# A change to a kernel

A Trainium2 kernel in raw Bass. Each change is traced through the code before it is run; then its result is given, and at the end why.

## The inputs

From the reference program:

~~~python
kernel_name = 'mk_gnn_ffn_d4_gnn_r8_e359c9'
~~~

The reference program's inputs, by name, type and shape:

~~~text
x: float32 [1250, 1024]
src: int32 [20000]
dst: int32 [20000]
edge_type_8: int32 [20000]
edge_weight: float32 [20000]
L0_gnn_rms_w: float32 [1024]
L0_gnn_W_down: float32 [1024, 256]
L0_gnn_Wl: float32 [256, 256]
L0_gnn_Wr: float32 [256, 256]
L0_gnn_att: float32 [4, 64]
L0_gnn_W_up: float32 [256, 1024]
L0_ffn_W_in: float32 [1024, 512]
L0_ffn_b_in: float32 [512]
L0_ffn_W_out: float32 [512, 1024]
L0_ffn_b_out: float32 [1024]
L1_gnn_weight: float32 [8, 1024, 1024]
L1_gnn_root: float32 [1024, 1024]
L1_gnn_bias: float32 [1024]
L1_gnn_w_gate: float32 [2048, 1024]
L1_gnn_b_gate: float32 [1024]
L1_ffn_ternary_weight: int32 [1024, 1024]
L1_ffn_bias: float32 [1024]
L1_ffn_act_scale: float32 []
L2_gnn_W: float32 [1024, 1024]
L2_gnn_a: float32 [1, 2048]
L2_ffn_clip_x: float32 [1]
L2_ffn_clip_down: float32 [1]
L2_ffn_w_gate: float32 [352, 1024]
L2_ffn_w_up: float32 [352, 1024]
L2_ffn_w_down: float32 [1024, 352]
L3_gnn_wenc: float32 [500, 1024]
L3_gnn_benc: float32 [500]
L3_gnn_wdec: float32 [1024, 500]
L3_gnn_bdec: float32 [1024]
L3_gnn_conv_weight: float32 [500, 500]
L3_gnn_lin_weight: float32 [500, 500]
L3_ffn_w1: float32 [8, 1024, 512]
L3_ffn_b1: float32 [8, 512]
L3_ffn_w2: float32 [8, 512, 1024]
L3_ffn_b2: float32 [8, 1024]
L3_ffn_wr: float32 [1024, 8]
L3_ffn_br: float32 [8]
~~~

## The kernel

This version passes the check below. Parts that the changes do not touch are left out, as marked.

~~~python
from contextlib import ExitStack
from types import SimpleNamespace
import concourse.bass as bass
from concourse import mybir
F32 = mybir.dt.float32
BF16 = mybir.dt.bfloat16
I32 = mybir.dt.int32
ALU = mybir.AluOpType
ACT = mybir.ActivationFunctionType
AX = mybir.AxisListType
RMAX = bass.bass_isa.ReduceOp.max
N = 1250
R = 125
T = N // R
D = 1024
KC = D // 128
E = 20000
EP = E // R
SLOT = 128
LANES = 4
NT = -(-((E + T * (SLOT - 1)) // SLOT) // LANES) * LANES
# ... lines 22 to 26 left out
ds = bass.ds
SRC, DST, YROW, CROW, LOC, WGT, TYP, REC = 0, 1, 2, 3, 4, 5, 6, 8
def semaphore(nc, st, name, pool_dma=False):
# ... lines 30 to 37 left out
def lanes(nc, st, name, n=2, pool_dma=False):
    return [semaphore(nc, st, f"{name}{u}", pool_dma) for u in range(n)]
def load_matrix(dst, src, chunk):
    return dst, src.rearrange("(c p) n -> p c n", p=chunk)
def make_constants(nc, K, edge_inputs):
    with ExitStack() as st:
        sem = lambda n: semaphore(nc, st, n)
        ones_set, consts_set = sem("ones_set"), sem("consts_set")
        with nc.Block() as block:
            @block.sync
            def _(sp):
                for dst, src in edge_inputs:
                    sp.dma_start(dst, src).then_inc(K.edges_in, 16)
                sp.dma_start(K.X[:, :, :], K.x_dram.rearrange("(t p) d -> p t d", p=R)).then_inc(K.x_in, 16)
                sp.wait_ge(K.x_in, 16)
            @block.vector
            def _(dve):
                dve.memset(K.ones[:, :], 1.0).then_inc(ones_set, 1)
                dve.wait_ge(consts_set, 3)
                dve.tensor_copy(K.identb[:, :], K.ident[:, :])
                for h in range(4):
                    dve.tensor_copy(K.ident4b[:, h, :], K.ident[:, :])
            @block.gpsimd
            def _(pool):
                pool.wait_ge(ones_set, 1)
                pool.affine_select(out=K.ident[:, :], in_=K.ones[:, :], compare_op=ALU.is_equal, fill=0.0,
                                   base=0, pattern=[[-1, 128]], channel_multiplier=1).then_inc(consts_set, 1)
                pool.affine_select(out=K.upper[:, :], in_=K.ones[:, :], compare_op=ALU.is_gt, fill=0.0,
                                   base=0, pattern=[[1, 128]], channel_multiplier=-1).then_inc(consts_set, 1)
                pool.iota(K.count[:, :], pattern=[[1, NT]], base=0, channel_multiplier=0,
                          allow_small_or_imprecise_dtypes=True).then_inc(consts_set, 1)
def sort_edges(nc, K, key, records, tile_node, table, name):
    with ExitStack() as st:
        sb = lambda n, s, d=F32: st.enter_context(nc.sbuf_tensor(f"{name}_{n}", s, d))
        sem = lambda n: semaphore(nc, st, f"{name}_{n}")
# ... lines 73 to 86 left out
        totals_set, ranks_ready, pos_ready = sem("totals_set"), sem("ranks_ready"), sem("pos_ready")
        blank_set, table_blank, loaded, sending = sem("blank_set"), sem("table_blank"), sem("loaded"), sem("sending")
# ... lines 89 to 92 left out
        with nc.Block() as block:
            @block.vector
            def _(dve):
# ... lines 96 to 161 left out
                dve.scalar_tensor_tensor(out=pay[:, :, REC:REC + 1], in0=pos[:, :].unsqueeze(2), scalar=float(NT),
# ... lines 163 to 177 left out
            def _(pe):
                pe.wait_ge(totals_set, 1)
                pe.matmul(ps[0:R, 0, 0:T], K.upper[0:R, 0:R], total[:, :], start=True, stop=True)
                pe.matmul(ps[:, 1, 0:T], K.ones[0:R, :], total[:, :], start=True, stop=True).then_inc(ranks_ready, 1)
            @block.gpsimd
            def _(pool):
                pool.wait_ge(table_blank, 16)
                with pool.Fori(0, EP // LANES) as i:
                    for u in range(LANES):
                        pool.wait_ge(lane_full[u], i + 1)
                        pool.sem_inc(sending, 1)
                        pool.indirect_dma_start(table[:, :], bass.IndirectOffsetOnAxis(ap=lane[:, u, REC:REC + 1], axis=0),
                                                lane[:, u, 0:REC], None).then_inc(lane_sent[u], 16)
            @block.sync
            def _(sp):
                sp.wait_ge(blank_set, 1)
                sp.dma_start(table.rearrange("(p t) c -> p (t c)", p=SLOT), blank[:, :, :].rearrange("p t c -> p (t c)")
                             ).then_inc(table_blank, 16)
                sp.wait_ge(table_blank, 16)
                for u in range(LANES):
                    sp.wait_ge(lane_sent[u], 16 * (EP // LANES))
# ... lines 199 to 216 stand in the diff
        stats = sb("stats", [R, T, 2, 6])
        mv = sb("mv", [R, T, 2])
        var = sb("var", [R, T])
# ... lines 220 to 225 stand in the diff
        rms_var, rms_in = sem("rms_var"), sem("rms_in")
        rows_full, turned, emptied = (lanes(nc, st, f"{name}_{n}") for n in ("rows_full", "turned", "emptied"))
        with nc.Block() as block:
            @block.sync
            def _(sp):
                if rms is not None:
                    with nc.allow_non_contiguous_dma(reason="one column per chunk"):
                        sp.dma_start(rms_w[:, :], rms.rearrange("(c p) -> p c", p=128)).then_inc(rms_in, 16)
                for dst, src, s in prefetch:
                    sp.dma_start(dst, src).then_inc(s, 16)
                if rms is not None:
                    sp.wait_ge(rms_in, 16)
            @block.vector
            def _(dve):
                dve.wait_ge(K.x_in, 16)
                with dve.Fori(0, T) as t:
                    x = K.X[:, ds(t, 1), :].rearrange("p a d -> p (a d)")
                    for h in range(2):
                        dve.bn_stats(stats[:, ds(t, 1), h, :].rearrange("p a d -> p (a d)"), x[:, 512 * h:512 * (h + 1)])
                dve.drain()
# ... lines 246 to 257 stand in the diff
                    dve.tensor_tensor(rms_sd[:, :], rms_sd[:, :], mv[:, :, 1:2].rearrange("p t a -> p (t a)"), ALU.mult)
                    dve.drain()
                    dve.tensor_scalar(rms_sd[:, :], rms_sd[:, :], 1e-6, None, ALU.add).then_inc(rms_var, 1)
# ... lines 261 to 276 stand in the diff
                    for u in range(2):
                        pe.wait_ge(emptied[u], i)
                        pe.wait_ge(rows_full[u], i + 1)
                        for k in range(KC):
                            last = pe.transpose(ps[u][:, k // 4, (k % 4) * R:(k % 4 + 1) * R],
                                                rows[:, u, 128 * k:128 * (k + 1)], K.ident[0:R, 0:R])
                        last.then_inc(turned[u], 1)
            @block.scalar
            def _(act):
                act.wait_ge(var_ready, 1)
                act.activation(sd[:, :], var[:, :], ACT.Sqrt).then_inc(sd_ready, 1)
                if rms is not None:
                    act.wait_ge(rms_in, 16)
                    act.wait_ge(rms_var, 1)
                    act.activation(root[:, :], rms_sd[:, :], ACT.Sqrt).then_inc(sd_ready, 1)
                with act.Fori(0, T // 2) as i:
                    for u in range(2):
                        act.wait_ge(turned[u], i + 1)
                        if rms is None:
                            for h in range(2):
                                last = act.activation(XT[:, 4 * h:4 * h + 4, ds((i * 2 + u) * R, R)],
                                                      ps[u][:, h, 0:4 * R].rearrange("p (c r) -> p c r", c=4), ACT.Copy)
                        else:
                            for k in range(KC):
                                last = act.activation(XT[:, k, ds((i * 2 + u) * R, R)],
                                                      ps[u][:, k // 4, (k % 4) * R:(k % 4 + 1) * R], ACT.Copy,
                                                      scale=rms_w[:, k:k + 1])
                        last.then_inc(emptied[u], 1)
def rows_product(nc, name, lhs, weights, width, consume, loaded=(), out_width=0, tables=(), fetch=None, prefetch=()):
    with ExitStack() as st:
        sb = lambda n, s, d=F32: st.enter_context(nc.sbuf_tensor(f"{name}_{n}", s, d))
# ... lines 308 to 312 left out
        rows_in = sb("rows_in", [R, 2, fetch.shape[1]]) if fetch is not None else None
# ... lines 314 to 318 left out
            def _(act):
                with act.Fori(0, T // 2) as i:
                    for u in range(2):
                        act.wait_ge(multiplied[u], i)
                        for n, a in enumerate(lhs):
                            last = act.activation(left[n][:, u, :, :], a[:, :, ds((i * 2 + u) * R, R)], ACT.Copy)
                        last.then_inc(left_full[u], 1)
# ... lines 326 to 341 left out
            def _(dve):
                with dve.Fori(0, T // 2) as i:
                    for u in range(2):
                        dve.drain()
                        if tables:
                            dve.wait_ge(stored[u], i * (16 * len(tables)))
                        if fetch is not None:
                            dve.wait_ge(fetched[u], (i + 1) * 16)
                        dve.wait_ge(multiplied[u], i + 1)
                        consume(dve, i * 2 + u, u, ps[u], out, rows_in).then_inc(consumed[u], 1)
# ... lines 352 to 373 left out
def columns_product(nc, name, XTs, weights, chunk, n_chunks, finish, loaded=(), prefetch=(), cols=COLS):
    with ExitStack() as st:
        sem = lambda n: semaphore(nc, st, f"{name}_{n}")
        ps = [st.enter_context(nc.psum_tensor(f"{name}_ps{u}", [128, 512], F32)) for u in range(4)]
        multiplied, finished = sem("multiplied"), sem("finished")
# ... lines 379 to 393 left out
            def _(act):
                for j, (m, (c0, c1)) in enumerate(parts):
                    act.wait_ge(multiplied, j + 1)
                    finish(act, m, c0, c1, ps[j % 4][0:chunk, 0:c1 - c0]).then_inc(finished, 1)
            @block.sync
            def _(sp):
                for dst, src, s in prefetch:
                    sp.dma_start(dst, src).then_inc(s, 16)
def turn_matrices(nc, K, name, jobs, loaded=()):
    with ExitStack() as st:
        sem = lambda n: semaphore(nc, st, f"{name}_{n}")
        dt = jobs[0][0].dtype
        ps = [st.enter_context(nc.psum_tensor(f"{name}_ps{u}", [128, 512], dt)) for u in range(4)]
        turned, copied = sem("turned"), sem("copied")
# ... lines 408 to 410 left out
        with nc.Block() as block:
            @block.tensor
            def _(pe):
                for s, v in loaded:
                    pe.wait_ge(s, v)
                for j, (src, dst, cp, c, b) in enumerate(parts):
# ... lines 417 to 422 left out
                    last.then_inc(turned, 1)
            @block.vector
            def _(dve):
                for j, (src, dst, cp, c, b) in enumerate(parts):
                    rp, nb = src.shape[0], min(4, src.shape[1] - b)
                    dve.wait_ge(turned, j + 1)
                    dve.tensor_copy(dst[:, c, b * rp:(b + nb) * rp], ps[j % 4][0:cp, 0:nb * rp]).then_inc(copied, 1)
def edge_pass(nc, K, name, records, tile_node, gathers, prepare, build, products, absorb, width,
              middle=None, setup=None):
    with ExitStack() as st:
        sem = lambda n: semaphore(nc, st, f"{name}_{n}")
# ... lines 434 to 437 left out
        fetching, indexed = sem("fetching"), lanes(nc, st, f"{name}_indexed", LANES)
# ... lines 439 to 497 left out
                def _(act):
                    with act.Fori(0, STEPS) as i:
                        for u in range(LANES):
                            act.wait_ge(prepared[u], i + 1)
                            middle(act, i * LANES + u, u).then_inc(middled[u], 1)
            @block.tensor
            def _(pe):
                with pe.Fori(0, STEPS) as i:
                    for u in range(LANES):
                        pe.wait_ge(absorbed[u % 2], i * 2 + u // 2)
                        pe.wait_ge(built[u], i + 1)
                        pe.wait_ge(gathered[u], (i + 1) * (16 * n_cols))
                        products(pe, u, ps[u % 2]).then_inc(multiplied[u], 1)
def turn_rows(nc, K, name, produce, cp, chunks, dst):
    with ExitStack() as st:
        rows = st.enter_context(nc.sbuf_tensor(f"{name}_rows", [R, 2, cp * chunks], F32))
        ps = [st.enter_context(nc.psum_tensor(f"{name}_ps{u}", [128, 2, 512], F32)) for u in range(2)]
        rows_full, turned, emptied = (lanes(nc, st, f"{name}_{n}") for n in ("rows_full", "turned", "emptied"))
        with nc.Block() as block:
            @block.vector
            def _(dve):
                with dve.Fori(0, T // 2) as i:
                    for u in range(2):
                        dve.wait_ge(turned[u], i)
                        produce(dve, i * 2 + u, rows[:, u, :]).then_inc(rows_full[u], 1)
            @block.tensor
            def _(pe):
                with pe.Fori(0, T // 2) as i:
                    for u in range(2):
                        pe.wait_ge(emptied[u], i)
                        pe.wait_ge(rows_full[u], i + 1)
                        for k in range(chunks):
                            last = pe.transpose(ps[u][0:cp, k // 4, (k % 4) * R:(k % 4 + 1) * R],
                                                rows[:, u, cp * k:cp * (k + 1)], K.ident[0:R, 0:R])
                        last.then_inc(turned[u], 1)
            @block.scalar
            def _(act):
                with act.Fori(0, T // 2) as i:
                    for u in range(2):
                        act.wait_ge(turned[u], i + 1)
                        for h in range(0, chunks, 4):
                            n = min(4, chunks - h)
                            last = act.activation(dst[:, h:h + n, ds((i * 2 + u) * R, R)],
                                                  ps[u][0:cp, h // 4, 0:n * R].rearrange("p (c r) -> p c r", c=n),
                                                  ACT.Copy)
                        last.then_inc(emptied[u], 1)
def largest(nc, K, name, src, out):
    with ExitStack() as st:
        part = st.enter_context(nc.sbuf_tensor(f"{name}_part", [128, 1], F32))
        reduced, shared = (semaphore(nc, st, f"{name}_{n}") for n in ("reduced", "shared"))
        p = src.shape[0]
        with nc.Block() as block:
            @block.vector
            def _(dve):
                dve.memset(part[:, :], 0.0)
                dve.drain()
                dve.tensor_reduce(part[0:p, :], src.rearrange("p c n -> p (c n)"), AX.X, ALU.max,
                                  apply_absolute_value=True).then_inc(reduced, 1)
            @block.gpsimd
            def _(pool):
                pool.wait_ge(reduced, 1)
                pool.partition_all_reduce(out[:, :], part[:, :], 128, RMAX).then_inc(shared, 1)
def quantize(nc, K, name, src, scale, whole, low=None, limits=None):
    p, C, n = src.shape
    with ExitStack() as st:
        a = st.enter_context(nc.sbuf_tensor(f"{name}_a", [p, 2, n], F32))
        q = st.enter_context(nc.sbuf_tensor(f"{name}_q", [p, 2, n], F32))
        with nc.Block() as block:
            @block.vector
            def _(dve):
                for c in range(C):
# ... lines 569 to 574 left out
                    elif low is None:
                        dve.tensor_scalar(whole[:, c, :], a[:, c % 2, :], ROUND, None, ALU.subtract)
                    else:
                        dve.tensor_scalar(q[:, c % 2, :], a[:, c % 2, :], ROUND, None, ALU.subtract)
# ... lines 579 to 581 left out
                        dve.tensor_scalar(whole[:, c, :], a[:, c % 2, :], ROUND, 256.0, ALU.subtract, ALU.mult)
                        dve.drain()
                        dve.tensor_tensor(low[:, c, :], q[:, c % 2, :], whole[:, c, :], ALU.subtract)
# ... lines 585 to 588 left out
        def _(dve):
            body(dve)
# ... lines 591 to 593 left out
        def _(act):
            body(act)
def transfers(nc, moves, name):
    with ExitStack() as st:
        moved = semaphore(nc, st, f"{name}_moved")
        with nc.Block() as block:
            @block.sync
            def _(sp):
                for dst, src in moves:
                    sp.dma_start(dst, src).then_inc(moved, 16)
                sp.wait_ge(moved, 16 * len(moves))
def add_to_x(K):
    def consume(dve, t, u, product, out, rows):
        x = K.X[:, ds(t, 1), :].rearrange("p a d -> p (a d)")
        return dve.tensor_tensor(x, x, product[:, 0:D], ALU.add)
# ... lines 609 to 643 stand in the diff
    dve.drain()
    if floor is not None:
        dve.tensor_scalar(amax, amax, floor, None, ALU.max)
        dve.drain()
    if temps is not None:
        divide(dve, 127.0, amax, inverse, temps)
    else:
        dve.reciprocal(inverse, amax)
# ... lines 652 to 654 left out
    for c in range(C):
        dve.tensor_scalar(work[:, c, :], src[:, c, :], inverse[:, c:c + 1], ROUND, ALU.mult, ALU.add)
    dve.drain()
    for c in range(C):
        dve.tensor_scalar(work[:, c, :], work[:, c, :], ROUND, None, ALU.subtract)
    dve.drain()
def attention_layer(nc, K, I):
    HID, H = 256, 4
    HD = HID // H
    with ExitStack() as st:
        sb = lambda n, s, d=F32: st.enter_context(nc.sbuf_tensor(f"l0_{n}", s, d))
        sem = lambda n: semaphore(nc, st, f"l0_{n}")
        weights_in = sem("weights_in")
# ... lines 668 to 676 left out
        xl, xr, m_table = K.scratch("xl", [N, HID]), K.scratch("xr", [N, HID]), K.scratch("m_table", [N, H])
        with ExitStack() as s2:
            XT = s2.enter_context(nc.sbuf_tensor("l0_XT", [128, KC, N], F32))
            hT = s2.enter_context(nc.sbuf_tensor("l0_hT", [128, 2, N], F32))
            w_down = s2.enter_context(nc.sbuf_tensor("l0_w_down", [128, KC, HID], F32))
            half = lambda w: w.rearrange("(c p) n -> p c n", p=128)
# ... lines 683 to 697 left out
        with ExitStack() as s2:
            sb2 = lambda n, s, d=F32: s2.enter_context(nc.sbuf_tensor(f"l0_{n}", s, d))
            g_l, g_r = sb2("g_l", [SLOT, LANES, HID]), sb2("g_r", [SLOT, LANES, HID])
            work = sb2("work", [SLOT, LANES, HID])
            spread = sb2("spread", [SLOT, LANES, H, SLOT])
            outside = sb2("outside", [SLOT, LANES, R], BF16)
            top = sb2("top", [R, H])
# ... lines 705 to 739 left out
        with ExitStack() as s2:
            sb2 = lambda n, s, d=F32: s2.enter_context(nc.sbuf_tensor(f"l0w_{n}", s, d))
            m_edge, whole, rest = (sb2(n, [SLOT, NT, H]) for n in ("m_edge", "whole", "rest"))
# ... lines 743 to 752 left out
        with ExitStack() as s2:
            sb2 = lambda n, s, d=F32: s2.enter_context(nc.sbuf_tensor(f"l0b_{n}", s, d))
# ... lines 755 to 854 left out
def gather_all(nc, name, records, table, col, dst):
    w = dst.shape[2]
    with ExitStack() as st:
        index = st.enter_context(nc.sbuf_tensor(f"{name}_index", [SLOT, LANES, 4], I32))
        rows = st.enter_context(nc.sbuf_tensor(f"{name}_rows", [SLOT, LANES, w], F32))
# ... lines 860 to 862 left out
        with nc.Block() as block:
            @block.gpsimd
            def _(pool):
                with pool.Fori(0, NT // LANES) as i:
                    for u in range(LANES):
# ... lines 868 to 872 left out
                        pool.indirect_dma_start(rows[:, u, :], None, table,
# ... lines 874 to 876 left out
            def _(dve):
                with dve.Fori(0, NT // LANES) as i:
                    for u in range(LANES):
                        dve.wait_ge(gathered[u], (i + 1) * 16)
                        dve.tensor_copy(flat(dst[:, ds(i * LANES + u, 1), :]), rows[:, u, :]).then_inc(kept[u], 1)
def quantized_ffn(nc, K, I):
    F = 512
    with ExitStack() as st:
        sb = lambda n, s, d=F32: st.enter_context(nc.sbuf_tensor(f"f0_{n}", s, d))
        weights_in = semaphore(nc, st, "f0_weights_in")
        w_q = sb("w_q", [128, KC, F], BF16)
        col_max = sb("col_max", [128, F])
        col_scale = sb("col_scale", [128, 4])
        b_in = sb("b_in", [128, 4])
        x_max, x_scale, h_scale = sb("x_max", [128, 1]), sb("x_scale", [128, 1]), sb("h_scale", [128, 1])
        h_max = sb("h_max", [128, 1])
        hT = sb("hT", [128, 4, N])
        temps = sb("temps", [128, 6, 4])
        wide_temps = hT[:, :, :].rearrange("p c n -> p (c n)")
        def scale_16(amax, scale, back):
            def body(dve):
                dve.tensor_scalar(amax[:, :], amax[:, :], 1e-8, None, ALU.max)
                dve.drain()
                divide(dve, 32767.0, amax[:, :], scale[:, :], [temps[:, n, 0:1] for n in range(6)])
                dve.tensor_scalar(amax[:, :], amax[:, :], back, None, ALU.mult)
            return body
        with ExitStack() as s2:
            sb2 = lambda n, s, d=F32: s2.enter_context(nc.sbuf_tensor(f"f0_{n}", s, d))
# ... lines 905 to 915 stand in the diff
                @block.vector
                def _(dve):
                    dve.wait_ge(weights_in, 16)
                    dve.tensor_reduce(part[:, :], w_in[:, :, :].rearrange("p c n -> p n c"), AX.X, ALU.max,
                                      apply_absolute_value=True).then_inc(reduced, 1)
                    dve.wait_ge(shared, 1)
                    dve.tensor_scalar(col_max[:, :], col_max[:, :], 1e-8, None, ALU.max)
                    dve.drain()
                    dve.nop().then_inc(quantized, 1)
                    divide(dve, 127.0, col_max[:, :], inverse[:, :], [wide_temps[:, n * F:(n + 1) * F] for n in range(6)])
# ... lines 926 to 928 left out
                    for c in range(KC):
                        dve.tensor_scalar(w_q[:, c, :], w_in[:, c, :], ROUND, ROUND, ALU.add, ALU.subtract)
                    dve.wait_ge(quantized, 2)
                    dve.tensor_scalar(col_scale[:, :], ps[:, 0:4], x_max[:, :], 1.0 / 127, ALU.mult, ALU.mult)
                @block.gpsimd
                def _(pool):
                    pool.wait_ge(reduced, 1)
                    pool.partition_all_reduce(col_max[:, :], part[:, :], 128, RMAX).then_inc(shared, 1)
                @block.tensor
                def _(pe):
                    pe.wait_ge(quantized, 1)
                    for m in range(4):
                        last = pe.matmul(ps[:, m:m + 1], col_max[0:1, 128 * m:128 * (m + 1)], K.ones[0:1, 0:1],
# ... lines 942 to 950 stand in the diff
        with ExitStack() as s2:
            v, square, num, den = (s2.enter_context(nc.sbuf_tensor(f"f0_{n}", [128, N], F32))
# ... lines 953 to 960 stand in the diff
        h_q = sb("h_q", [128, 4, N])
        transfers(nc, [(w_out[:, :, :], I.L0_ffn_W_out.rearrange("(c p) n -> p c n", p=128)),
                       (b_out[:, :], I.L0_ffn_b_out.unsqueeze(0).broadcast_to([R, D]))], "f0_w")
        largest(nc, K, "f0_hmax", hT[:, :, :], h_max)
        on_vector(nc, scale_16(h_max, h_scale, 1.0 / 32767))
        quantize(nc, K, "f0_qh", hT[:, :, :], h_scale, h_q[:, :, :])
        def quantize_w(dve):
            quantize_rows(dve, w_out[:, :, :], row_max[:, :], w_out[:, :, :], inverse[:, :], floor=1e-8,
                          temps=[temps[:, n, 0:4] for n in range(6)])
# ... lines 970 to 976 stand in the diff
            dve.drain()
            return dve.tensor_tensor(x, x, b_out[:, :], ALU.add)
        rows_product(nc, "f0_down", [h_q[:, :, :]], [w_out[:, :, :]], D, consume)
def relational_layer(nc, K, I):
    M = NR + 2
    with ExitStack() as st:
        Y = K.scratch("Y", [M * N, D])
        with ExitStack() as s2:
            XT = s2.enter_context(nc.sbuf_tensor("l1_XT", [128, KC, N], F32))
# ... lines 986 to 991 left out
            normalize(nc, K, XT, "l1_norm", prefetch=[
# ... lines 993 to 995 left out
            H = T // 2
            with nc.Block() as block:
                @block.sync
                def _(sp):
                    def store(r, v):
                        with sp.Fori(0, H) as i:
                            for u in range(2):
                                sp.wait_ge(copied[u], (r * 2 + v) * H + i + 1)
                                sp.wait_ge(K.edges_in, 64)
                                sp.dma_start(Y[ds((r * 2 + v) * N + (i * 2 + u) * R, R), :], out[:, u, :]
# ... lines 1006 to 1022 left out
                def _(act):
                    with act.Fori(0, M) as r:
                        with act.Fori(0, H) as i:
                            for u in range(2):
                                act.wait_ge(multiplied[u], r * H + i)
                                act.activation(left[:, u, :, :], XT[:, :, ds((i * 2 + u) * R, R)], ACT.Copy
                                               ).then_inc(left_full[u], 1)
# ... lines 1030 to 1047 left out
                def _(dve):
                    with dve.Fori(0, M) as r:
                        with dve.Fori(0, H) as i:
                            for u in range(2):
                                dve.wait_ge(stored[u], (r * H + i) * 16)
                                dve.wait_ge(multiplied[u], r * H + i + 1)
                                dve.tensor_copy(out[:, u, :], ps[u][:, :]).then_inc(copied[u], 1)
# ... lines 1055 to 1089 left out
        with nc.sbuf_tensor("l1_xn", [R, D], F32) as xn, nc.sbuf_tensor("l1_z", [R, D], F32) as z:
# ... lines 1091 to 1103 left out
def ternary_ffn(nc, K, I):
    with ExitStack() as st:
        sb = lambda n, s, d=F32: st.enter_context(nc.sbuf_tensor(f"f1_{n}", s, d))
# ... lines 1107 to 1109 left out
        scale, inverse = sb("scale", [128, 1]), sb("inverse", [128, 1])
        q = sb("q", [128, KC, N], BF16)
        with ExitStack() as s2:
            sb2 = lambda n, s, d=F32: s2.enter_context(nc.sbuf_tensor(f"f1_{n}", s, d))
            XT = sb2("XT", [128, KC, N])
# ... lines 1115 to 1135 left out
def graph_attention_layer(nc, K, I):
    with ExitStack() as st:
        sb = lambda n, s, d=F32: st.enter_context(nc.sbuf_tensor(f"l2_{n}", s, d))
# ... lines 1139 to 1141 left out
        with ExitStack() as s2:
            sb2 = lambda n, s, d=F32: s2.enter_context(nc.sbuf_tensor(f"l2_{n}", s, d))
            XT, w, a = sb2("XT", [128, KC, N]), sb2("w", [128, KC, D]), sb2("a", [R, 2 * D])
# ... lines 1145 to 1161 left out
        with ExitStack() as s2:
            sb2 = lambda n, s, d=F32: s2.enter_context(nc.sbuf_tensor(f"l2_{n}", s, d))
# ... lines 1164 to 1186 left out
        low = sb("low", [R, T, D])
        inv = sb("inv", [R, T])
        def divide(dve):
            dve.tensor_scalar(inv[:, :], flat(acc[:, :, D + 1:D + 2]), 1e-5, None, ALU.add)
            dve.drain()
            dve.reciprocal(inv[:, :], inv[:, :])
            dve.drain()
            for t in range(T):
                dve.tensor_scalar(low[:, t, :], acc[:, t, 0:D], inv[:, t:t + 1], 0.0, ALU.mult, ALU.min)
                dve.tensor_scalar(acc[:, t, 0:D], acc[:, t, 0:D], inv[:, t:t + 1], 0.0, ALU.mult, ALU.max)
# ... lines 1197 to 1204 left out
def gated_ffn(nc, K, I):
    F, FP = 352, 88
    FC = F // FP
    with ExitStack() as st:
        sb = lambda n, s, d=F32: st.enter_context(nc.sbuf_tensor(f"f2_{n}", s, d))
# ... lines 1210 to 1214 left out
        x_max, h_max = sb("x_max", [128, 1]), sb("h_max", [128, 1])
        inverse = sb("inverse", [128, 2])
        down_scale = sb("down_scale", [R, D])
        gate, up = sb("gate", [FP, FC, N]), sb("up", [FP, FC, N])
        m_table = K.scratch("f2_m", [D, 1])
        with ExitStack() as s2:
            sb2 = lambda n, s, d=F32: s2.enter_context(nc.sbuf_tensor(f"f2_{n}", s, d))
            w_g, w_u, w_d = sb2("w_g", [FP, FC, D]), sb2("w_u", [FP, FC, D]), sb2("w_d", [128, KC, F])
            q_g, q_u, q_d = (sb2("q_g", [FP, FC, D], BF16), sb2("q_u", [FP, FC, D], BF16), sb2("q_d", [128, KC, F], BF16))
            inv = sb2("inv", [128, KC])
            transfers(nc, [(w_g[:, :, :], I.L2_ffn_w_gate.rearrange("(c p) n -> p c n", p=FP)),
# ... lines 1226 to 1240 left out
            with nc.allow_non_contiguous_dma(reason="a column of scales per chunk"):
                transfers(nc, [(m_table.rearrange("(c p) a -> p (c a)", p=128), m_d[:, :])], "f2_m")
            transfers(nc, [(down_scale[:, :], m_table.rearrange("d a -> a d").broadcast_to([R, D]))], "f2_s")
        def scale_8(amax, clip, inverse):
            def body(dve):
                dve.tensor_scalar(amax[:, :], amax[:, :], clip, 1.0 / 127, ALU.mult, ALU.mult)
                dve.drain()
                dve.reciprocal(inverse, amax[:, :])
            return body
# ... lines 1250 to 1257 stand in the diff
                dve.tensor_scalar(m_g[:, :], m_g[:, :], x_max[0:FP, :], None, ALU.mult)
                dve.tensor_scalar(m_u[:, :], m_u[:, :], x_max[0:FP, :], None, ALU.mult)
            on_vector(nc, scales)
            columns_product(nc, "f2_gate", [q[:, :, :]], [w_gT[:, :, :]], FP, FC,
                            lambda act, m, c0, c1, p: act.activation(gate[:, m, c0:c1], p, ACT.Silu, scale=m_g[:, m:m + 1]))
            columns_product(nc, "f2_up", [q[:, :, :]], [w_uT[:, :, :]], FP, FC,
                            lambda act, m, c0, c1, p: act.activation(up[:, m, c0:c1], p, ACT.Copy, scale=m_u[:, m:m + 1]))
        on_vector(nc, lambda dve: dve.tensor_tensor(gate[:, :, :], gate[:, :, :], up[:, :, :], ALU.mult))
        largest(nc, K, "f2_hmax", gate[:, :, :], h_max)
        on_vector(nc, scale_8(h_max, clips[:, 1:2], inverse[:, 1:2]))
        h_q = sb("h_q", [FP, FC, N], BF16)
        quantize(nc, K, "f2_qh", gate[:, :, :], inverse[:, 1:2], h_q[:, :, :], limits=(-128.0, 127.0))
        with nc.sbuf_tensor("f2_y", [R, D], F32) as y:
            def consume(dve, t, u, product, out, rows):
                x = flat(K.X[:, ds(t, 1), :])
# ... lines 1273 to 1276 left out
            rows_product(nc, "f2_down", [h_q[:, :, :]], [w_dT[:, :, :]], D, consume)
def convolution_layer(nc, K, I):
    M, MP, MC = 500, 125, 4
    with ExitStack() as st:
        sb = lambda n, s, d=F32: st.enter_context(nc.sbuf_tensor(f"l3_{n}", s, d))
# ... lines 1282 to 1284 left out
        H2 = K.scratch("H2", [N, M])
        hout = sb("hout", [R, T, M])
        with ExitStack() as s2:
            sb2 = lambda n, s, d=F32: s2.enter_context(nc.sbuf_tensor(f"l3_{n}", s, d))
            hT = sb2("hT", [MP, MC, N])
            with ExitStack() as s3:
                sb3 = lambda n, s, d=F32: s3.enter_context(nc.sbuf_tensor(f"l3_{n}", s, d))
# ... lines 1292 to 1306 left out
                XT = sb3("XT", [128, KC, N])
# ... lines 1308 to 1338 left out
def expert_ffn(nc, K, I):
    NE, F, FC = 8, 512, 4
    with ExitStack() as st:
        sb = lambda n, s, d=F32: st.enter_context(nc.sbuf_tensor(f"f3_{n}", s, d))
        XT = sb("XT", [128, KC, N])
# ... lines 1344 to 1352 left out
        with ExitStack() as s2:
            sb2 = lambda n, s, d=F32: s2.enter_context(nc.sbuf_tensor(f"f3_{n}", s, d))
# ... lines 1355 to 1388 left out
        hT = sb("hT", [128, FC, N])
# ... lines 1390 to 1397 left out
        P, H = len(parts), T // 2
        with nc.Block() as block:
# ... lines 1400 to 1440 left out
            def _(act):
                with act.Fori(0, NE // 2) as i:
                    for v in range(2):
# ... lines 1444 to 1449 left out
                        with act.Fori(0, H) as t:
                            for u in range(2):
                                act.wait_ge(multiplied[u], e * H + t)
                                act.activation(left[:, u, :, :], hT[:, :, ds((t * 2 + u) * R, R)], ACT.Copy).then_inc(left_full[u], 1)
# ... lines 1454 to 1472 left out
def gnn_ffn_stack(nc, I, out, upto=None, only=None):
    ctx = ExitStack()
    with ctx:
        sb = lambda n, s, d=F32: ctx.enter_context(nc.sbuf_tensor(n, s, d))
        sem = lambda n: semaphore(nc, ctx, n)
        K = SimpleNamespace()
        K.scratch = lambda n, s, d=F32: nc.dram_tensor(n, s, d, kind="Internal").ap()
        K.x_dram = I.x
        K.act_scale = I.L1_ffn_act_scale
        K.X = sb("X", [R, T, D])
        K.mean, K.rstd = sb("mean", [R, T]), sb("rstd", [R, T])
        K.ones, K.ident, K.upper = sb("ones", [128, 128]), sb("ident", [128, 128]), sb("upper", [128, 128])
        K.identb, K.ident4b = sb("identb", [128, 128], BF16), sb("ident4b", [128, 4, 128], BF16)
        K.count, K.round = sb("count", [128, NT]), sb("round", [128, 1])
        K.by_dst, K.by_src = sb("by_dst", [SLOT, NT, REC], I32), sb("by_src", [SLOT, NT, REC], I32)
        K.dst_tile, K.src_tile = sb("dst_tile", [1, NT], I32), sb("src_tile", [1, NT], I32)
        K.edges_in, K.x_in = sem("edges_in"), sem("x_in")
        K.inv_count = K.scratch("inv_count", [N * NR, 1])
        def checkpoint(name):
            if upto == name:
                raise Stop
        K.checkpoint = checkpoint
        with ExitStack() as st:
            sb2 = lambda n, s, d=F32: st.enter_context(nc.sbuf_tensor(n, s, d))
# ... lines 1497 to 1537 left out
~~~

## The check

Each version is built for the chip and then run in the instruction-level simulator with its race detector on. The run must end, and the outputs must be finite and agree with the reference within bounds. A version can fail by a data race, a semaphore race, a deadlock, NaN or inf, wrong values, a read of memory that it has not written, or a refusal by the build. The simulator fills memory that was never written with NaN and refuses most reads of bytes that still belong to an earlier tile.

## Change 1, to the kernel above

~~~diff
--- before.py
+++ after.py
@@ -199,18 +199,78 @@
                 sp.dma_start(records[:, :, :].rearrange("p t c -> p (t c)"), table.rearrange("(p t) c -> p (t c)", p=SLOT)
                              ).then_inc(loaded, 16)
                 sp.wait_ge(loaded, 16)
-def inverse_root(dve, v, root, out):
-    dve.reciprocal(out, root)
-    dve.drain()
-    dve.tensor_tensor(root, out, out, ALU.mult)
-    dve.drain()
-    dve.tensor_tensor(root, root, v, ALU.mult)
-    dve.drain()
-    dve.tensor_scalar(root, root, -0.5, 1.5, ALU.mult, ALU.add)
-    dve.drain()
-    dve.tensor_tensor(out, out, root, ALU.mult)
-    dve.drain()
-def normalize(nc, K, XT, name, rms=None, prefetch=()):
+def split(dve, v, high, low):
+    dve.tensor_scalar(low, v, 4097.0, None, ALU.mult)
+    dve.drain()
+    dve.tensor_tensor(high, low, v, ALU.subtract)
+    dve.drain()
+    dve.tensor_tensor(high, low, high, ALU.subtract)
+    dve.drain()
+    dve.tensor_tensor(low, v, high, ALU.subtract)
+    dve.drain()
+def divide(dve, num, den, out, temps):
+    dh, dl, qh, ql, rest, part = temps
+    split(dve, den, dh, dl)
+    dve.reciprocal(part, den)
+    dve.drain()
+    if isinstance(num, float):
+        dve.memset(rest, num)
+    else:
+        dve.tensor_copy(rest, num)
+    dve.drain()
+    dve.tensor_tensor(out, rest, part, ALU.mult)
+    dve.drain()
+    split(dve, out, qh, ql)
+    for a, b in ((dh, qh), (dl, qh), (dh, ql), (dl, ql)):
+        dve.tensor_tensor(part, a, b, ALU.mult)
+        dve.drain()
+        dve.tensor_tensor(rest, rest, part, ALU.subtract)
+        dve.drain()
+    dve.reciprocal(part, den)
+    dve.drain()
+    dve.tensor_tensor(rest, rest, part, ALU.mult)
+    dve.drain()
+    dve.tensor_tensor(out, out, rest, ALU.add)
+    dve.drain()
+def refine_root(dve, v, root, temps):
+    high, low, rest, part = temps
+    split(dve, root, high, low)
+    dve.tensor_tensor(part, high, high, ALU.mult)
+    dve.drain()
+    dve.tensor_tensor(rest, v, part, ALU.subtract)
+    dve.drain()
+    dve.tensor_tensor(part, high, low, ALU.mult)
+    dve.drain()
+    dve.scalar_tensor_tensor(out=rest, in0=part, scalar=-2.0, in1=rest, op0=ALU.mult, op1=ALU.add)
+    dve.drain()
+    dve.tensor_tensor(part, low, low, ALU.mult)
+    dve.drain()
+    dve.tensor_tensor(rest, rest, part, ALU.subtract)
+    dve.drain()
+    dve.reciprocal(part, root)
+    dve.drain()
+    dve.scalar_tensor_tensor(out=rest, in0=rest, scalar=0.5, in1=part, op0=ALU.mult, op1=ALU.mult)
+    dve.drain()
+    dve.tensor_tensor(root, root, rest, ALU.add)
+    dve.drain()
+def divide_rows(dve, x, mean, rstd, sd_high, sd_low, work, out, turned, i):
+    q, high, rest = work[:, 0, :], work[:, 1, :], work[:, 2, :]
+    dve.drain()
+    dve.tensor_scalar(rest, x, mean, None, ALU.subtract)
+    dve.tensor_scalar(q, x, mean, rstd, ALU.subtract, ALU.mult)
+    dve.drain()
+    dve.wait_ge(turned, i)
+    dve.scalar_tensor_tensor(out=out, in0=q, scalar=4097.0, in1=q, op0=ALU.mult, op1=ALU.subtract)
+    dve.drain()
+    dve.scalar_tensor_tensor(out=high, in0=q, scalar=4097.0, in1=out, op0=ALU.mult, op1=ALU.subtract)
+    dve.drain()
+    dve.tensor_tensor(out, q, high, ALU.subtract)
+    for half, part in ((sd_high, high), (sd_high, out), (sd_low, high), (sd_low, out)):
+        dve.drain()
+        dve.scalar_tensor_tensor(out=rest, in0=part, scalar=half, in1=rest, op0=ALU.mult, op1=ALU.add)
+    dve.drain()
+    return dve.scalar_tensor_tensor(out=out, in0=rest, scalar=rstd, in1=q, op0=ALU.mult, op1=ALU.add)
+def normalize(nc, K, XT, name, rms=None, prefetch=(), magnitude=None, precise=False):
     with ExitStack() as st:
         sb = lambda n, s, d=F32: st.enter_context(nc.sbuf_tensor(f"{name}_{n}", s, d))
         sem = lambda n: semaphore(nc, st, f"{name}_{n}")
@@ -220,6 +280,11 @@
         sd = sb("sd", [R, T])
         rows = sb("rows", [R, 2, D])
         rms_sd, root = sb("rms_sd", [R, T]), sb("root", [R, T])
+        temps, top, most = sb("temps", [R, 6, T]), sb("top", [R, 2, T]), sb("most", [128, 1])
+        topped = sem("topped")
+        if precise:
+            sums, work = sb("sums", [R, 32]), sb("work", [R, 3, D])
+            sd_high, sd_low = sb("sd_high", [R, T]), sb("sd_low", [R, T])
         rms_w = sb("rms_w", [128, KC])
         ps = [st.enter_context(nc.psum_tensor(f"{name}_ps{u}", [128, 2, 512], F32)) for u in range(2)]
         var_ready, sd_ready = sem("var_ready"), sem("sd_ready")
@@ -246,12 +311,51 @@
                 for t in range(T):
                     dve.bn_aggr(mv[:, t, :], stats[:, t, :, :])
                 dve.drain()
+                if precise:
+                    for t in range(T):
+                        row = K.X[:, t, :]
+                        dve.tensor_reduce(sums[:, :], row.rearrange("p (a b) -> p a b", a=32), AX.X, ALU.add)
+                        dve.drain()
+                        dve.tensor_reduce(mv[:, t, 0:1], sums[:, :], AX.X, ALU.add)
+                        dve.drain()
+                        dve.tensor_scalar(mv[:, t, 0:1], mv[:, t, 0:1], 1.0 / D, None, ALU.mult)
+                        dve.drain()
+                        dve.tensor_scalar(work[:, 0, :], row, mv[:, t, 0:1], None, ALU.subtract)
+                        dve.drain()
+                        dve.tensor_tensor(work[:, 0, :], work[:, 0, :], work[:, 0, :], ALU.mult)
+                        dve.drain()
+                        dve.tensor_reduce(sums[:, :], work[:, 0, :].rearrange("p (a b) -> p a b", a=32), AX.X, ALU.add)
+                        dve.drain()
+                        dve.tensor_reduce(mv[:, t, 1:2], sums[:, :], AX.X, ALU.add)
+                        dve.drain()
+                        dve.tensor_scalar(mv[:, t, 1:2], mv[:, t, 1:2], 1.0 / D, None, ALU.mult)
+                        dve.drain()
                 dve.tensor_copy(K.mean[:, :], mv[:, :, 0:1].rearrange("p t a -> p (t a)"))
                 dve.tensor_scalar(var[:, :], mv[:, :, 1:2].rearrange("p t a -> p (t a)"), 1e-5, None, ALU.add
                                   ).then_inc(var_ready, 1)
                 dve.wait_ge(sd_ready, 1)
-                inverse_root(dve, var[:, :], sd[:, :], K.rstd[:, :])
+                refine_root(dve, var[:, :], sd[:, :], [temps[:, n, :] for n in range(4)])
+                dve.reciprocal(K.rstd[:, :], sd[:, :])
+                dve.drain()
+                if magnitude is not None:
+                    dve.tensor_reduce(top[:, 0, :], K.X[:, :, :], AX.X, ALU.max)
+                    dve.tensor_reduce(top[:, 1, :], K.X[:, :, :], AX.X, ALU.min)
+                    dve.drain()
+                    dve.tensor_tensor(top[:, 0, :], top[:, 0, :], K.mean[:, :], ALU.subtract)
+                    dve.tensor_tensor(top[:, 1, :], K.mean[:, :], top[:, 1, :], ALU.subtract)
+                    dve.drain()
+                    dve.tensor_tensor(top[:, 0, :], top[:, 0, :], top[:, 1, :], ALU.max)
+                    dve.drain()
+                    divide(dve, top[:, 0, :], sd[:, :], top[:, 1, :], [temps[:, n, :] for n in range(6)])
+                    dve.memset(most[:, :], 0.0)
+                    dve.drain()
+                    dve.tensor_reduce(most[0:R, :], top[:, 1, :], AX.X, ALU.max).then_inc(topped, 1)
                 scale = K.rstd
+                if precise:
+                    split(dve, sd[:, :], sd_high[:, :], sd_low[:, :])
+                    dve.tensor_scalar(sd_high[:, :], sd_high[:, :], -1.0, None, ALU.mult)
+                    dve.tensor_scalar(sd_low[:, :], sd_low[:, :], -1.0, None, ALU.mult)
+                    dve.drain()
                 if rms is not None:
                     dve.tensor_tensor(rms_sd[:, :], K.rstd[:, :], K.rstd[:, :], ALU.mult)
                     dve.drain()
@@ -261,16 +365,28 @@
                     dve.wait_ge(sd_ready, 2)
                     dve.tensor_copy(var[:, :], rms_sd[:, :])
                     dve.drain()
-                    inverse_root(dve, var[:, :], root[:, :], sd[:, :])
+                    refine_root(dve, var[:, :], root[:, :], [temps[:, n, :] for n in range(4)])
+                    dve.reciprocal(sd[:, :], root[:, :])
+                    dve.drain()
                     dve.tensor_tensor(sd[:, :], sd[:, :], K.rstd[:, :], ALU.mult)
                     dve.drain()
                     scale = sd
                 with dve.Fori(0, T // 2) as i:
                     for u in range(2):
+                        t = ds(i * 2 + u, 1)
+                        x = K.X[:, t, :].rearrange("p a d -> p (a d)")
+                        if precise:
+                            divide_rows(dve, x, K.mean[:, t], K.rstd[:, t], sd_high[:, t], sd_low[:, t], work, rows[:, u, :],
+                                        turned[u], i).then_inc(rows_full[u], 1)
+                            continue
                         dve.wait_ge(turned[u], i)
-                        dve.tensor_scalar(rows[:, u, :], K.X[:, ds(i * 2 + u, 1), :].rearrange("p a d -> p (a d)"),
-                                          K.mean[:, ds(i * 2 + u, 1)], scale[:, ds(i * 2 + u, 1)],
+                        dve.tensor_scalar(rows[:, u, :], x, K.mean[:, t], scale[:, t],
                                           ALU.subtract, ALU.mult).then_inc(rows_full[u], 1)
+            if magnitude is not None:
+                @block.gpsimd
+                def _(pool):
+                    pool.wait_ge(topped, 1)
+                    pool.partition_all_reduce(magnitude[:, :], most[:, :], 128, RMAX)
             @block.tensor
             def _(pe):
                 with pe.Fori(0, T // 2) as i:
@@ -609,35 +725,6 @@
     return consume
 def flat(ap):
     return ap.rearrange("p a d -> p (a d)")
-def divide(dve, num, den, out, temps):
-    dh, dl, qh, ql, rest, part = temps
-    def split(v, high, low):
-        dve.tensor_scalar(low, v, 4097.0, None, ALU.mult)
-        dve.drain()
-        dve.tensor_tensor(high, low, v, ALU.subtract)
-        dve.drain()
-        dve.tensor_tensor(high, low, high, ALU.subtract)
-        dve.drain()
-        dve.tensor_tensor(low, v, high, ALU.subtract)
-        dve.drain()
-    split(den, dh, dl)
-    dve.reciprocal(out, den)
-    dve.drain()
-    dve.tensor_scalar(out, out, num, None, ALU.mult)
-    dve.drain()
-    split(out, qh, ql)
-    dve.memset(rest, num)
-    for a, b in ((dh, qh), (dl, qh), (dh, ql), (dl, ql)):
-        dve.tensor_tensor(part, a, b, ALU.mult)
-        dve.drain()
-        dve.tensor_tensor(rest, rest, part, ALU.subtract)
-        dve.drain()
-    dve.reciprocal(part, den)
-    dve.drain()
-    dve.tensor_tensor(rest, rest, part, ALU.mult)
-    dve.drain()
-    dve.tensor_tensor(out, out, rest, ALU.add)
-    dve.drain()
 def quantize_rows(dve, src, amax, work, inverse, floor=None, temps=None):
     C = src.shape[1]
     dve.tensor_reduce(amax, src, AX.X, ALU.max, apply_absolute_value=True)
@@ -905,11 +992,10 @@
             XT = sb2("XT", [128, KC, N])
             w_in = sb2("w_in", [128, KC, F])
             part, inverse = sb2("part", [128, F]), sb2("inverse", [128, F])
-            normalize(nc, K, XT, "f0_norm", prefetch=[
+            normalize(nc, K, XT, "f0_norm", magnitude=x_max, precise=True, prefetch=[
                 (w_in[:, :, :], I.L0_ffn_W_in.rearrange("(c p) n -> p c n", p=128), weights_in)])
             with nc.allow_non_contiguous_dma(reason="a column of biases per chunk"):
                 transfers(nc, [(b_in[:, :], I.L0_ffn_b_in.rearrange("(c p) -> p c", p=128))], "f0_b")
-            largest(nc, K, "f0_xmax", XT[:, :, :], x_max)
             on_vector(nc, scale_16(x_max, x_scale, 1.0 / 32767))
             reduced, shared, quantized = (semaphore(nc, s2, f"f0_{n}") for n in ("reduced", "shared", "quantized"))
             with nc.psum_tensor("f0_ps", [128, 512], F32) as ps, nc.Block() as block:
@@ -942,9 +1028,7 @@
                                          start=True, stop=True)
                     last.then_inc(quantized, 1)
             high, low = sb2("high", [128, KC, N], BF16), sb2("low", [128, KC, N], BF16)
-            transfers(nc, [(nc.dram_tensor("dbg_wq", (128,KC,F), BF16, kind="ExternalOutput").ap(), w_q[:, :, :]),(nc.dram_tensor("dbg_xt", (128,KC,N), F32, kind="ExternalOutput").ap(), XT[:, :, :]),(nc.dram_tensor("dbg_xs", (128,1), F32, kind="ExternalOutput").ap(), x_scale[:, :]),(nc.dram_tensor("dbg_xm", (128,1), F32, kind="ExternalOutput").ap(), x_max[:, :])], "dbgw")
             quantize(nc, K, "f0_qx", XT[:, :, :], x_scale, high[:, :, :], low[:, :, :])
-            transfers(nc, [(nc.dram_tensor("dbg_hi", (128,KC,N), BF16, kind="ExternalOutput").ap(), high[:, :, :]),(nc.dram_tensor("dbg_lo", (128,KC,N), BF16, kind="ExternalOutput").ap(), low[:, :, :])], "dbgq")
             columns_product(nc, "f0_up", [high[:, :, :], low[:, :, :]], [w_q[:, :, :], w_q[:, :, :]], 128, 4,
                             lambda act, m, c0, c1, p: act.activation(hT[:, m, c0:c1], p, ACT.Identity,
                                                                      scale=col_scale[:, m:m + 1], bias=b_in[:, m:m + 1]))
@@ -953,8 +1037,7 @@
                                    for n in ("v", "square", "num", "den"))
             on_vector(nc, lambda dve: [gelu(dve, hT[:, m, :], v[:, :], square[:, :], num[:, :], den[:, :])
                                        for m in range(4)])
-        dh = nc.dram_tensor("dbg_h", (128,4,N), F32, kind="ExternalOutput").ap()
-        transfers(nc, [(dh, hT[:, :, :])], "dbgh")
+        K.checkpoint("f0_h")
         w_out = sb("w_out", [128, 4, D])
         b_out = sb("b_out", [R, D])
         row_max, inverse = sb("row_max", [128, 4]), sb("row_inverse", [128, 4])
@@ -970,7 +1053,6 @@
             for c in range(4):
                 dve.tensor_scalar(w_out[:, c, :], w_out[:, c, :], row_max[:, c:c + 1], 1.0 / 127, ALU.mult, ALU.mult)
         on_vector(nc, quantize_w)
-        transfers(nc, [(nc.dram_tensor("dbg_hq", (128,4,N), F32, kind="ExternalOutput").ap(), h_q[:, :, :]),(nc.dram_tensor("dbg_wo", (128,4,D), F32, kind="ExternalOutput").ap(), w_out[:, :, :])], "dbgo")
         def consume(dve, t, u, product, out, rows):
             x = flat(K.X[:, ds(t, 1), :])
             dve.scalar_tensor_tensor(out=x, in0=product[:, 0:D], scalar=h_max[0:R, :], in1=x, op0=ALU.mult, op1=ALU.add)
@@ -1250,8 +1332,7 @@
         with ExitStack() as s2:
             sb2 = lambda n, s, d=F32: s2.enter_context(nc.sbuf_tensor(f"f2_{n}", s, d))
             XT, q = sb2("XT", [128, KC, N]), sb2("q", [128, KC, N], BF16)
-            normalize(nc, K, XT, "f2_norm")
-            largest(nc, K, "f2_xmax", XT[:, :, :], x_max)
+            normalize(nc, K, XT, "f2_norm", magnitude=x_max)
             on_vector(nc, scale_8(x_max, clips[:, 0:1], inverse[:, 0:1]))
             quantize(nc, K, "f2_q", XT[:, :, :], inverse[:, 0:1], q[:, :, :], limits=(-128.0, 127.0))
             def scales(dve):
~~~

### Trace

1. Hunks in order.
- Hunk 1: `inverse_root` is removed; `split`, a `divide` that accepts a tensor `num`, `refine_root` and `divide_rows` are added; `normalize` gains `magnitude` and `precise`.
- Hunk 2: new buffers `temps` [R,6,T], `top` [R,2,T], `most` [128,1], semaphore `topped`; under `precise` also `sums`, `work` [R,3,D], `sd_high`, `sd_low`.
- Hunk 3: precise mean and variance into `mv`; `refine_root` on `sd`; the `magnitude` branch; negated halves of `sd`.
- Hunk 4: the rms path uses `refine_root`; the row loop calls `divide_rows`; a new Pool stream runs `partition_all_reduce` into `magnitude`.
- Hunk 5: the old `divide` is removed.
- Hunks 6 to 9: `f0_norm` is called with `magnitude=x_max, precise=True`; `largest` "f0_xmax" and the debug transfers go; `K.checkpoint("f0_h")` is added.
- Hunk 10: `f2_norm` is called with `magnitude=x_max`; `largest` "f2_xmax" goes.

2. `divide` and `split`. Does any read follow its writer without a drain? `split` drains after each of its four lines. `reciprocal(part, den)` is drained, the write of `rest` is drained, then `out = rest*part` is drained. Every subtraction in the loop sits behind a drain. Callers pass `127.0` and `32767.0`, both floats, so they take the memset branch. The call inside `graph_attention_layer` uses its own local `divide`. In the magnitude call `num` is `top[:,0,:]` and `out` is `top[:,1,:]`, disjoint, and a drain precedes the call. Each hazard is closed by a drain.

3. Precise statistics. `sums` [125,32] is reduced from a 32×32 view of 1024 elements. For t=0 the second reduce reads `sums` after a drain, and the later rewrite of `sums` is several drains on. For t=9 the last `tensor_scalar` on `mv[:,9,1:2]` is followed by a drain before `tensor_copy(K.mean, ...)`. Both columns of `mv` are written for all ten t.

4. `sd` across engines. ACT waits `var_ready`, writes `sd`, raises `sd_ready` to 1. DVE waits `sd_ready >= 1` before `split` reads `sd`. `var` was written by DVE, and the chain `var_ready` then `sd_ready` orders it. `refine_root` forms v − high² − 2·high·low − low², multiplies by 0.5/root and adds it to root, which is a Newton step for the square root. `sd` now holds the root, and `K.rstd` its reciprocal, drained.

5. Rms path. `rms_sd` is built from `K.rstd` after the drain. ACT writes `root` only, after `rms_var`. `tensor_copy(var, rms_sd)` follows the wait `sd_ready >= 2`, which covers both ACT's read of `var` and the DVE write of `rms_sd`. `reciprocal(sd, root)` follows the final drain of `refine_root`, and the multiply by `K.rstd` follows another drain. The value equals the old inverse root times `K.rstd`.

6. Magnitude branch. `K.mean` was written before many drains. `top[:,0,:] = max − mean` reads and writes row 0; `top[:,1,:] = mean − min` touches row 1 only. After the division `most` is zeroed on 128 partitions, drained, and partitions 0 to 124 receive the row maximum. All values are non-negative, so the zeros in partitions 125 to 127 cannot change the maximum. The result is max |x − mean| / sd over all rows, the quantity `largest` took from `XT`. `topped` goes 0 to 1 once, with one waiter.

7. The Pool write of `x_max`. The old `largest` attached `.then_inc(shared, 1)`; the new call has no increment. Does the next reader race? In the printed `largest` no instruction waits on `shared`, and `scale_16` read `x_max` in a later block through `on_vector`. The removed block therefore carried only the wait on `reduced`, which `topped` replaces. The order between writer and reader was the end of the block, and it still is: the write lies in the `normalize` block, the read in a later one. The body of `on_vector` and the exit of a block are left out. Other cross-block writes carry no increment either, such as `col_scale`, written by DVE and read by ACT in the next block. No printed line makes the reader's order depend on the dropped increment.

8. `divide_rows`, trip i=0, u=0 (t=0). Drain; `rest = x − mean` and `q = (x − mean)·rstd` write different slices of `work`; drain; `turned[0] >= 0` passes. `out = 4097q − q`, `high = 4097q − out`, `out = q − high` give the split of q. Is `high` overwritten or `out` read early? The loop drains before each of its four steps, the first drain covering the write of `out`. `rest` becomes (x − mean) − sd·q, since the halves are negated, and the last line gives q + rest·rstd. The value is the refined quotient.

9. Buffer reuse in that loop. The last instruction of u=0 reads `rest` and `q`; u=1 begins with `dve.drain()` before rewriting them. For i=2, u=1 (t=5), `rows[:,1,:]` is first written after `wait_ge(turned[1], 2)`, which PE raises on the last transpose of trip 1; the Trainium skill page "PSUM — Partial Sum Buffer" states that matmuls start and complete in program order. PE reads after `rows_full[u] >= i+1`, raised by the final write only, so the intermediate contents are never seen. For i=4, t is 8 and 9, within T=10; `rows_full[u]` ends at 5, one increment per trip in either branch because of `continue`. No wait is left unmet.

10. Operands. `mean`, `rstd`, `sd_high[:, t]` are [125,1] fp32 pointer scalars at a dynamic offset, starting at partition 0 like the tensor inputs, so the start-partition comparison in "VectorE: DVE Perf Modes" holds. New in this loop is a dynamic scalar on `scalar_tensor_tensor`, once per instruction; the Trainium skill does not say how many dynamic offsets a loop may hold. Each `divide_rows` call has two dynamic reads of x and about eight dynamic scalars, a moderate count. No new operand lies in PSUM.

11. Space during `f0_norm`, bytes per partition. Global: X 40960, three constants 1536, bf16 identities 1280. NT: (20000 + 1270)//128 = 166, rounded up to 168; `count` 672, `by_dst` and `by_src` 10752, tile tables 1344; about 56.6 KB. FFN: `w_q` 8192, `col_max` 2048, `hT` 20000, `XT` 40000, `w_in` 16384, `part` and `inverse` 4096; about 90.8 KB. `normalize`: `rows` 8192, `work` 12288, small items about 1.6 KB. The total is near 170 KB against about 208 KiB. The later peak with `high` and `low` is unchanged.

12. Removed transfers. Each waited only on its own `moved` semaphore. `K.checkpoint` is set in `gnn_ffn_stack` and raises only when `upto` equals "f0_h". If `x_max` differs from the true maximum of `XT` by a rounding step, `f2_q` is called after `scale_8`, and in `f0_qx` one count past 32767 still splits into a multiple of 256 and a small remainder.

13. Weighing. No certain fault was found in the printed lines. The riskiest new access is the Pool write of `magnitude` without an increment, read by DVE in a later block; the block boundary orders it, as nothing ever waited on `shared`. Next are the rewrite of `rows` in `divide_rows`, closed by `dve.wait_ge(turned, i)`, and a builder limit on dynamic operands. The arithmetic moves toward higher precision and the debug outputs are gone. The version is expected to pass.

Verdict before the run: it passes the check (chance of passing: 72 in 100).

### Result

The version passed the check.

## Why change 1 passed

A near version failed with a data race:

~~~text
RaceCondition: Single-core race (core 0)
WRITE(l0_norm_temps) without proper synchronization with prior op READ(l0_norm_temps) which is DVE instruction #523, but this WRITE is only synchronized with DVE instructions through #522.
Prior Instruction I-712 : DVE TensorTensor out=[dt.float32@l0_norm_temps_set+20:[[60, 125], [1, 10]]] in=[dt.float32@l0_norm_var_set:[[10, 125], [1, 10]], dt.float32@l0_norm_temps_set+30:[[60, 125], [1, 10]]] op=AluOpType.subtract 
Current Instruction I-713 : DVE TensorTensor out=[dt.float32@l0_norm_temps_set+30:[[60, 125], [1, 10]]] in=[dt.float32@l0_norm_temps_set:[[60, 125], [1, 10]], dt.float32@l0_norm_temps_set+10:[[60, 125], [1, 10]]] op=AluOpType.mult 
~~~

From that version to this one (the hunks that bear on the fault; 9 others are left out):

~~~diff
--- before.py
+++ after.py
@@ -239,10 +239,13 @@
     dve.drain()
     dve.tensor_tensor(rest, v, part, ALU.subtract)
+    dve.drain()
     dve.tensor_tensor(part, high, low, ALU.mult)
     dve.drain()
     dve.scalar_tensor_tensor(out=rest, in0=part, scalar=-2.0, in1=rest, op0=ALU.mult, op1=ALU.add)
+    dve.drain()
     dve.tensor_tensor(part, low, low, ALU.mult)
     dve.drain()
     dve.tensor_tensor(rest, rest, part, ALU.subtract)
+    dve.drain()
     dve.reciprocal(part, root)
     dve.drain()
~~~

The weakest place is `refine_root`, which reuses `part` on consecutive Vector instructions. In the near version `dve.tensor_tensor(rest, v, part, ALU.subtract)` was followed directly by `dve.tensor_tensor(part, high, low, ALU.mult)`.

The message names this pair. A row of `temps` holds 6 × 10 = 60 elements, so `high`, `low`, `rest` and `part` start at offsets 0, 10, 20 and 30. I-712 reads `l0_norm_var` and +30 and writes +20. I-713 reads 0 and +10 and writes +30. The write is synchronized only through #522, and the read is #523.

The rule comes from the message: the race detector does not accept program order on the Vector engine as ordering a write after an earlier read of the same bytes. The `dve.drain()` added between the two lines closes the pair. Two more drains guard the same pattern, before `dve.tensor_tensor(part, low, low, ALU.mult)` and before `dve.reciprocal(part, root)`. Leaving out either one would likely race too (not run). The removed `inverse_root` drained after every instruction.

The Trainium skill page "VectorE: DVE Perf Modes" reports stale data for a same-engine read after a write. It does not say what a write after a read does, so harm on a chip from the near version is open, and the simulator pass does not settle it.

The trace in hindsight. Step 13 decided it, but the trace skipped the real risk: step 4 checked only the arithmetic of `refine_root`, not the three rewrites of `part` and their drains.

Step 7 is false in "read by ACT in the next block": the `quantize` block "f0_qx" comes first, and `columns_product` reads `col_scale` after it. Step 11 is false in "small items about 1.6 KB": the printed shapes give 1284 bytes, and the total stays near 170 KB.

Step 7 rested on the left-out `on_vector` and block exit, step 12 on left-out lines of `quantize`, and step 10 on a guess about dynamic operands. The pass settles, for this check, the Pool write without an increment and the dynamic scalars.

To carry over. When a change adds a chain of Vector instructions that reuse a scratch slice, check each overwrite against the instruction that last read the slice, as well as each read against its writer. The race detector wants a drain or wait between both kinds of pair, at least where the overwriting instruction does not itself read the slice.
